# A change to a kernel

A Trainium2 kernel in raw Bass. Each change is traced through the code before it is run; then its result is given, and at the end why.

## The inputs

From the reference program:

~~~python
kernel_name = 'mk_gps_d1_gnn_r8_08c565'
~~~

The reference program's inputs, by name, type and shape:

~~~text
x: float32 [6250, 256]
src: int32 [100000]
dst: int32 [100000]
edge_attr_64: float32 [100000, 64]
node_vec1: float32 [6250, 1]
L0_gnn_W_self: float32 [256, 256]
L0_gnn_W_func: float32 [256, 256]
L0_gnn_W_att: float32 [1, 576]
L0_mix_Wq: float32 [256, 256]
L0_mix_bq: float32 [256]
L0_mix_Wk: float32 [256, 256]
L0_mix_bk: float32 [256]
L0_mix_Wv: float32 [256, 256]
L0_mix_bv: float32 [256]
L0_mix_Wo: float32 [256, 256]
L0_mix_bo: float32 [256]
L0_mix_W1: float32 [256, 1024]
L0_mix_b1: float32 [1024]
L0_mix_W2: float32 [1024, 256]
L0_mix_b2: float32 [256]
L0_mix_ln1_g: float32 [256]
L0_mix_ln1_b: float32 [256]
L0_mix_ln2_g: float32 [256]
L0_mix_ln2_b: float32 [256]
L0_ffn_router_w1: float32 [256, 128]
L0_ffn_router_b1: float32 [128]
L0_ffn_router_w2: float32 [128, 6]
L0_ffn_router_b2: float32 [6]
L0_ffn_expert_w1: float32 [6, 256, 256]
L0_ffn_expert_b1: float32 [6, 256]
L0_ffn_expert_w2: float32 [6, 256, 256]
L0_ffn_expert_b2: float32 [6, 256]
L0_ffn_expert_w3: float32 [6, 256, 256]
L0_ffn_expert_b3: float32 [6, 256]
~~~

## The kernel

This version passes the check below. Parts that the changes do not touch are left out, as marked.

~~~python
from contextlib import ExitStack
import concourse.bass as bass
from concourse import mybir
F32 = mybir.dt.float32
I32 = mybir.dt.int32
U32 = mybir.dt.uint32
BF16 = mybir.dt.bfloat16
F32R = mybir.dt.float32r
ALU = mybir.AluOpType
ACT = mybir.ActivationFunctionType
AX = mybir.AxisListType
N, D = 6250, 256
E, ED = 100000, 64
R = 125
GROUP = 2 * R
GROUPS = N // GROUP
BLOCKS = N // R
# ... lines 18 to 23 left out
RUN = 17
RUNS = STEPS // RUN
# ... lines 26 to 28 left out
RIN = [(RUNS + 2 - k) // 3 for k in range(3)] + [0]
# ... lines 30 to 39 left out
EXPERTS = 6
# ... lines 41 to 47 left out
LN = 6
CBUF = 4
WIN = BLOCKS + RUN - 1
WINDOW = [(max(0, RUN * k - BLOCKS + 1), min(RUN * k + RUN, LISTS)) for k in range(RUNS)]
# ... lines 52 to 57 left out
GIN = [(GROUPS + LN - 1 - k) // LN for k in range(LN)]
KB, PB, KK = 5, 3, (0, 1)
HELD = 4
KEY_GROUPS = list(range(GROUPS - HELD, GROUPS)) + list(range(GROUPS - HELD))
KV = [-36, -36, -35, -34, -33, -32, -31, -28, -25, -22, -19, -16, -11, -7, -3, 1] + [6 + 6 * i for i in range(GROUPS - 16)]
KIN = [len([q for q in range(HELD, GROUPS) if q % KB == k]) for k in range(KB)]
# ... lines 64 to 73 left out
SLOT = {p: n for n, p in enumerate(PRODUCTS)}
READ_BY = {"func": "scored", "index": "a_done", "blocks": "spread"}
XB = 4
# ... lines 77 to 80 left out
TOUT = [(GROUPS + XB - 1 - k) // XB for k in range(XB)]
# ... lines 82 to 84 left out
T = 128
JT = T // 128
BACK = 6
PACK = 9
EPACK = 7
PARTS = (9, 10, 6)
ROUTE0 = (None, 0, 11)
RANKS_IN = (6, 1, 1)
TILES = tuple((2 * GROUP * n + EXPERTS * (T - 1)) // T for n in PARTS)
GROUP0 = tuple(sum(PARTS[:k]) for k in range(len(PARTS)))
TILE0 = tuple(sum(TILES[:k]) for k in range(len(PARTS)))
ALL_TILES = sum(TILES)
PART_OF = [k for k, n in enumerate(PARTS) for _ in range(n)]
TPART = [k for k, n in enumerate(TILES) for _ in range(n)]
FILLS = tuple(-(-T * n // (128 * (GROUPS - 1))) for n in TILES)
class Own:
    def __init__(self, eng, sem, per, group):
        self.eng, self.sem, self.per, self.group, self.k = eng, sem, per, group, 0
# ... lines 103 to 107 left out
    def end(self):
        assert self.k == self.per, (self.k, self.per)
def freed(eng, sem, count):
    if not (isinstance(count, int) and count <= 0):
        eng.wait_ge(sem, count)
# ... lines 113 to 117 left out
def build(nc, x, src, dst, attr, wselfT, wfuncT, wfunc, att_nodes, att_edge, wq, wk, wv, wo, w1, w2,
          bq, b1, bkv, rowvecs, rw1, rb1, rw2, rb2, ew1, ew2, ew3, eb1, eb2, eb3, out):
    assert STEPS >= LISTS + BLOCKS - 1 and QS * CS == STEPS
    ctx = ExitStack()
    with ctx:
        def sb(name, shape, dt=F32, stack=ctx):
            return stack.enter_context(nc.sbuf_tensor(name, shape, dt))
        sems = {}
        def s(name):
            if name not in sems:
                sems[name] = ctx.enter_context(nc.semaphore(name))
            return sems[name]
        xn_rows = nc.dram_tensor("xn_rows", (N, D), F32).ap()
        xnT_d = nc.dram_tensor("xnT_d", (GROUPS, 128, 2 * GROUP), F32).ap()
        mix_rows = nc.dram_tensor("mix_rows", (N, D), F32).ap()
        func_rows = nc.dram_tensor("func_rows", (N, ROW), F32).ap()
        ew_d = nc.dram_tensor("ew_d", (LISTS, R), F32).ap()
        blk_d = nc.dram_tensor("blk_d", (STEPS,), I32).ap()
        rel_d = nc.dram_tensor("rel_d", (STEPS, R), BF16).ap()
# ... lines 137 to 144 stand in the diff
        ident = sb("ident", [128, 128])
        bmask = sb("bmask", [128, 128])
        iota_r = sb("iota_r", [R, R])
        iota_e = sb("iota_e", [R, EXPERTS])
# ... lines 149 to 153 left out
        iota_p = sb("iota_p", [128, 1])
        iota_h = sb("iota_h", [R, BLOCKS])
# ... lines 156 to 159 left out
        rb2_bc = sb("rb2_bc", [R, EXPERTS])
# ... lines 161 to 164 left out
        eb_c = sb("eb_c", [128, 2, EXPERTS, 2])
        wself_s = sb("wself_s", [128, 2, D])
        rw1_s = sb("rw1_s", [128, 2, 128])
        rw2_s = sb("rw2_s", [128, EXPERTS])
        attn_c = sb("attn_c", [128, 2, 2])
        sc = sb("sc", [R, BLOCKS])
        blk_pk = sb("blk_pk", [1, GROUPS * PACK], I32)
        acc = sb("acc", [R, BLOCKS * (D + 1)])
        accv = acc[:].rearrange("p (b n) -> p b n", n=D + 1)
        def early(k, n=LROW):
            return acc[0:QS, k * (LROW + 4):k * (LROW + 4) + n]
        src_i, dst_i, src_f, dst_f, rel_l = early(0).bitcast(I32), early(1).bitcast(I32), early(2), early(3), early(4)
# ... lines 177 to 181 left out
        spread = acc[0:BLOCKS, after_reset:after_reset + CS * QS // 2].bitcast(BF16)
        after_spread = after_reset + CS * QS // 2 + 1
        s2_c = acc[0:BLOCKS, after_spread:after_spread + 2 * R].rearrange("p (k n) -> p k n", k=2)
        after_c = after_spread + 2 * R
        s2_b = acc[0:BLOCKS, after_c:after_c + 192].bitcast(BF16).rearrange("p (k n) -> p k n", k=PART)
# ... lines 187 to 190 left out
        assert after_gates + 6 * D + PART * 3 * D // 2 <= BLOCKS * (D + 1)
        tabs = acc[0:QS, after_s2:after_s2 + 8 * CS].rearrange("p (k n) -> p k n", k=8)
        tab_i = acc[0:QS, after_s2 + 80:after_s2 + 80 + 2 * CS].bitcast(I32).rearrange("p (k n) -> p k n", k=2)
        pre = acc[0:QS, after_s2 + 100:after_s2 + 100 + TABLES * CS].rearrange("p (k n) -> p k n", k=TABLES)
        gates = acc[0:RUNS, after_s2 + 140:after_s2 + 140 + (TABLES + 2 + 4) * RUN].rearrange("p (k n) -> p k n", n=RUN)
# ... lines 196 to 203 stand in the diff
            size = 1
            for a in shape[1:]:
                size *= a
# ... lines 207 to 220 left out
        mv_all = sb("mv_all", [R, BLOCKS, 2])
        rstd_all, nmr, r1 = sb("rstd_all", [R, BLOCKS]), sb("nmr", [R, BLOCKS]), sb("r1", [R, BLOCKS])
# ... lines 223 to 226 left out
        assert all(n_xT[g % XB].offset == k_xT[q].offset and n_x[g % LN].offset == k_x[q].offset for q, g in enumerate(KEY_GROUPS[:HELD]))
# ... lines 228 to 235 left out
        blocks_oh = w(14, [QS, CS, BLOCKS])
# ... lines 237 to 242 left out
        NB = 2 * max(PARTS)
        per = work[0:R, 512 * 14:512 * 16]
        rden, have = per[:, 0:BLOCKS], per[:, 50:100]
        nm_b = sb("nm_b", [R, BLOCKS])
# ... lines 247 to 249 left out
        rt_i = per[:, 450:550].rearrange("p (b k) -> p b k", k=2).bitcast(I32)
# ... lines 251 to 263 left out
        ring = wexp[0:R, :].rearrange("p (t n) -> p t n", n=ROW)
        LATE = 3 * EXPERTS * 2 * D
        wexpv = wexp[:, 0:LATE].rearrange("p (l e c n) -> p l e c n", l=3, e=EXPERTS, c=2)
        rx = wexp[0:R, LATE:LATE + 8 * NB].rearrange("p (k n) -> p k n", k=8)
        r_cum = wexp[0:R, LATE + 200:LATE + 200 + NB * EXPERTS]
        r_e = wexp[0:R, LATE + 400:LATE + 400 + 4 * EXPERTS].rearrange("p (k n) -> p k n", k=4)
        te_f = wexp[0:1, LATE + 430:LATE + 430 + EPACK * EPACK]
        six = wexp[0:R, LATE + 490:LATE + 490 + EXPERTS]
        tri, ones = wexp[0:R, LATE + 500:LATE + 500 + R], wexp[0:R, LATE + 630:LATE + 630 + R]
        assert 8 * NB <= 200 and NB * EXPERTS <= 200 and LATE + 630 + R <= RING * ROW
# ... lines 274 to 276 left out
        blk_row = wexp[0:1, 2640:2640 + STEPS].bitcast(I32)
        blk_f = wexp[0:1, 3500:3500 + STEPS]
        blk_s = wexp[0:1, 4360:4360 + GROUPS * PACK]
        assert FB * 2 * ROW <= 1600 and 4360 + GROUPS * PACK <= RING * ROW
# ... lines 281 to 296 left out
        a_src = sb("a_src", [R, QS, CS], I32, stack=place)
# ... lines 298 to 300 left out
        onehot = sb("onehot", [R, AHEAD, R], stack=place)
        place.close()
# ... lines 303 to 309 stand in the diff
                                                             .rearrange("p (c n) -> p c n", c=2) for k in range(2)]
        o_in = [g_all[0:R, 11 + k] for k in range(4)]
        o_out = [g_all[0:R, 15, k] for k in range(2)]
        b3_bc = g_all[:, 16:19].rearrange("p a j n -> p (a j) n")
# ... lines 314 to 317 left out
        bank = [ctx.enter_context(nc.psum_tensor(f"bank{i}", [128, 512], F32)) for i in range(8)]
# ... lines 319 to 322 left out
        def ph(b):
            return bank[b][:, :].rearrange("p (c n) -> p c n", c=2)
        def apart(eng, name):
            eng.sem_inc(s(name), 1)
        def blocks_of_part(p):
            return range(2 * GROUP0[p], 2 * (GROUP0[p] + PARTS[p]))
        def after_tile(k):
            p = TPART[k]
# ... lines 331 to 343 stand in the diff
            return [(k, n + LEAD - RUN * k) for k in range(max(0, (n + LEAD) // RUN - 1), min(RUNS, (n + LEAD) // RUN + 1))]
        def mix_at(n):
# ... lines 346 to 355 left out
        def _(sp):
            def load(sem, dst_, src_):
                sp.dma_start(dst_, src_).then_inc(s(sem), 16)
            def load_rows(sem, dst_, src_):
                for a, b in ((0, SPLIT), (SPLIT, R)):
                    sp.dma_start(dst_[a:b], src_[a:b]).then_inc(s(sem), 16)
            with nc.allow_non_contiguous_dma(reason="one index of each pair of edge tiles"):
                load("dlast_in", dlast[:], dst.rearrange("(p k e) -> p k e", k=KEYS, e=R)[:, :, R - 1:R]
                     .rearrange("p k e -> p (k e)"))
            cols = lambda t: t.rearrange("(c p) n -> p c n", p=128)
            def x_in(g):
                freed(sp, s("turned"), g - LN + 1)
                load_rows(f"group_in{g % LN}", n_x[g % LN], rows_of(x, g))
            def columns_out(g):
                sp.wait_ge(s("columns"), g + 1)
                load(f"tiles_out{g % XB}", xnT_d[g], n_xT[g % XB].rearrange("p c n -> p (c n)"))
            attr_v = attr.rearrange("(c p q k) f -> c q p k f", p=R, q=PIECES, k=EDGES)
            def attr_in(p):
                freed(sp, s("attr_used"), p - 1)
                load_rows(f"attr_in{p % 2}", attr_s[:, p % 2], attr_v[p // PIECES][p % PIECES])
            def ew_out(c):
                sp.wait_ge(s("attr_used"), PIECES * (c + 1))
                freed(sp, s("ew_out"), 16 * c)
                load("ew_out", ew_d[CHUNK * c:CHUNK * (c + 1)].rearrange("t e -> (t e)").rearrange("(p k) -> p k", p=R), ew_c[:, c % 2])
            def mix_weights(k):
                if k >= LOADS_MIX - 4:
                    a = k - LOADS_MIX + 4
                    load("w2_in", rv[:, a, :], rowvecs[(1, 2, 4, 5)[a]:(1, 2, 4, 5)[a] + 1, :].to_broadcast([R, D]))
                else:
                    to, src_ = ((wo_s[:], cols(wo)), (bv_r[:], bkv[:, D:2 * D]), (wq_s[:], cols(wq)), (w1_s[:], cols(w1)), (w2_s[:], cols(w2)),
                                (bq_c[:], bq), (b1_c[:], b1),
                                (rb2_bc[:], rb2.to_broadcast([R, EXPERTS])), (rb1_c[:], rb1), (eb_c[:, 0], eb1), (eb_c[:, 1], eb2),
                                (wself_s[:], cols(wselfT)), (rw1_s[:], cols(rw1)), (rw2_s[:], rw2))[k]
                    load("w2_in", to, src_)
# ... lines 390 to 402 left out
            for g in range(GROUPS):
# ... lines 404 to 409 left out
                if g == 6:
                    sp.wait_ge(s("blk_out"), 16)
                    load("blk_in", blk_row, blk_d[None, :])
                    sp.wait_ge(s("consts"), CONSTS)
# ... lines 414 to 435 left out
            def run_in(k):
# ... lines 437 to 439 left out
                load(f"run_in{h}", rowt[:, h, 0:R], reset_d[RUN * k:RUN * (k + 1)])
                load(f"run_in{h}", ctab[:, h], gate_d[0:2, RUN * k:RUN * (k + 1)].rearrange("(o k) z -> o k z", o=1))
                load(f"run_in{h}", frel[:, h], gate_d[2:3, RUN * k:RUN * (k + 1)].to_broadcast([R, RUN]))
                load(f"run_in{h}", row_of[:, h], gate_d[3:4, RUN * k:RUN * (k + 1)].to_broadcast([WIN, RUN]))
                sp.wait_ge(s("ew_out"), 16 * ((min(RUN * k + RUN, LISTS) - 1) // CHUNK + 1))
                load(f"run_in{h}", ew_w[0:b - a, h], ew_d[a:b])
            def kv_in(q):
                g = KEY_GROUPS[q]
                sp.wait_ge(s(f"tiles_out{g % XB}"), 16 * (g // XB + 1))
                if q == HELD:
                    sp.wait_ge(s("turned"), GROUPS - HELD)
                elif q < HELD + KB:
                    was = KEY_GROUPS[q - KB]
                    sp.wait_ge(s(f"tiles_out{was % XB}"), 16 * TOUT[was % XB])
                freed(sp, s("kv_ps"), 2 * (q - KB + 1))
                load(f"kv_in{q % KB}", k_xT[q % KB].rearrange("p c n -> p (c n)"), xnT_d[g])
                freed(sp, s("kv_sum"), q - KB + 1)
                load_rows(f"kv_in{q % KB}", k_x[q % KB], rows_of(x, g))
            kv_in(HELD)
            sp.wait_ge(s("gates"), 4)
            load("tables_out", by_run(gate_d), gates[:, TABLES + 2:, :])
# ... lines 461 to 467 left out
            def mix_in(g):
# ... lines 469 to 471 left out
                load("m_xnT", xnT_in.rearrange("p c n -> p (c n)"), xnT_d[g])
            def x_again(g):
# ... lines 474 to 476 left out
                load_rows("m_x_in", m_xs[g % 2], rows_of(x, g))
            def xn_out(g):
                sp.wait_ge(s("xn_made"), 2 * (GROUPS - HELD + g + 1))
                load_rows("xn_out", rows_of(xn_rows, g), m_xs[g % 2])
            def mix_out(g):
                sp.wait_ge(s("m_out"), g + 1)
                load_rows("m_stored", rows_of(mix_rows, g), m_o)
            fill_v = [t.rearrange("(g a p) d -> g p a d", a=FILLS[p], p=128) for p, t in enumerate(sorted_d)]
# ... lines 485 to 491 stand in the diff
                        kv_in(q)
                for p in range(FIRST + 2, ALL_PIECES):
# ... lines 494 to 503 left out
                for k in range(LOADS_MIX):
# ... lines 505 to 517 left out
            def group_in(g):
                freed(sp, s("c_t"), g - CBUF + 1)
                freed(sp, s("c_x1"), g - CBUF + 1)
                load(f"group_in{g % CBUF}", c_xnT[g % CBUF].rearrange("p c n -> p (c n)"), xnT_d[g])
                for to, rows in ((c_xn, xn_rows), (c_x2, mix_rows)):
                    load_rows(f"group_in{g % CBUF}", to[g % CBUF], rows_of(rows, g))
# ... lines 524 to 527 left out
            group_in(0)
            group_in(1)
            sp.wait_ge(s("stepped"), STEPS)
            sp.wait_ge(s("summed"), STEPS)
            group_in(2)
            group_in(3)
            load("b3_in", b3_bc.rearrange("p e n -> p (e n)"), eb3.rearrange("e n -> (e n)")[None, :].to_broadcast([128, EXPERTS * D]))
            for g in range(4, GROUPS):
                group_in(g)
                for n in range(2 * (g - 4), min(2 * (g - 3), LOADS_LATE)):
                    load("wexp_in", wexpv[:, n // EXPERTS, n % EXPERTS], cols((ew1, ew2, ew3)[n // EXPERTS][n % EXPERTS]))
            def tile_in(k):
                p = TPART[k]
# ... lines 541 to 553 stand in the diff
            sp.wait_ge(s("filled"), 16 * len(PARTS) * (GROUPS - 1))
            sp.wait_ge(s("c_t"), GROUPS)
            for k in range(5):
                tile_in(k)
# ... lines 558 to 568 stand in the diff
        def _(pool):
            own = Own(pool, s("pool_own"), 0, 0)
            iota = dict(allow_small_or_imprecise_dtypes=True)
            pool.iota(iota_k[:], [[1, KEYS]], base=0, channel_multiplier=KEYS, **iota).then_inc(s("consts"), 1)
            pool.iota(iota_q, [[1, QS]], base=0, channel_multiplier=0, **iota).then_inc(s("consts"), 1)
            pool.iota(iota_s[:], [[1, CS]], base=0, channel_multiplier=CS, **iota).then_inc(s("consts"), 1)
            pool.memset(ones_p[:], 1.0).then_inc(s("consts"), 1)
            pool.memset(ones_row[:], 1.0).then_inc(s("consts"), 1)
            pool.iota(iota_t[:], [[1, EPACK * EPACK]], base=0, channel_multiplier=0, **iota).then_inc(s("consts"), 1)
# ... lines 578 to 580 left out
            pool.affine_select(out=ident[:], in_=ident[:], compare_op=ALU.not_equal, fill=1.0, base=0,
                               pattern=[[-1, 128]], channel_multiplier=1).then_inc(s("consts"), 1)
            bm = bmask[:].rearrange("p (b k) -> p b k", k=HEAD)
            own.did(pool.affine_select(out=bm, in_=bm, compare_op=ALU.is_ge, fill=0.0, base=0,
                                       pattern=[[-HEAD, 128 // HEAD], [0, HEAD]], channel_multiplier=1))
            own.settle()
            pool.affine_select(out=bm, in_=bm, compare_op=ALU.is_ge, fill=0.0, base=HEAD - 1,
                               pattern=[[HEAD, 128 // HEAD], [0, HEAD]],
                               channel_multiplier=-1).then_inc(s("consts"), 1)
            pool.iota(iota_r[:], [[1, R]], base=0, channel_multiplier=0, **iota).then_inc(s("consts"), 1)
            pool.iota(iota_e[:], [[1, EXPERTS]], base=0, channel_multiplier=0, **iota).then_inc(s("consts"), 1)
            pool.memset(zrow, 0.0).then_inc(s("consts"), 1)
            pool.memset(eps_d[:], 1e-6).then_inc(s("consts"), 1)
            pool.memset(ones_c[:], 1.0).then_inc(s("consts"), 1)
            pool.iota(iota_w[:], [[0, 1]], base=1 - BLOCKS, channel_multiplier=RUN, **iota).then_inc(s("consts"), 1)
            own.did(pool.memset(before[:], -1.0))
# ... lines 597 to 602 stand in the diff
                for d_, s_ in ((src_i, src), (dst_i, dst)):
                    pool.indirect_dma_start(d_[:, c * R:(c + 1) * R], None,
                                            s_.rearrange("(t e) -> t e", e=R), at).then_inc(s("sd_in"), 16)
            def step_rows(n):
                freed(pool, s("stepped"), n - RING + 1)
                pool.indirect_dma_start(ring[:, n % RING, :], None, func_rows,
                                        bass.IndirectOffsetOnAxis(ap=a_src[:, n // CS, n % CS:n % CS + 1], axis=0)
                                        ).then_inc(s(f"rows_in{n // RUN % 3}"), 16)
            pool.wait_ge(s("a_done"), 4)
            pool.wait_ge(s("tab_dve"), TAB_DVE["packed"])
            for k in range(FB):
# ... lines 614 to 641 stand in the diff
                return pe.matmul(o, l, r, start=first, stop=last_, **kw)
            pe.wait_ge(s("tab_dve"), TAB_DVE["lists"])
            pe.wait_ge(s("consts"), 4)
# ... lines 645 to 655 left out
            pe.wait_ge(s("consts"), CONSTS)
# ... lines 657 to 686 left out
            for i in range(GROUPS + 1):
# ... lines 688 to 696 left out
                if i == BLOCKS_AT:
                    pe.wait_ge(s("tab_dve"), TAB_DVE["blocks"])
                    for c in range(CS):
                        if c % JH == 0:
                            bank_read("blocks", 0, c // JH)
                        last = pe.transpose(its_bank("blocks", 0, c // JH)[0:BLOCKS, c % JH * QS:(c % JH + 1) * QS], blocks_oh[:, c, :],
# ... lines 703 to 705 left out
            pe.transpose(bank[2][0:BLOCKS, 0:R], sc[:], ident[0:R, 0:R]).then_inc(s("look_ps"), 1)
# ... lines 707 to 714 left out
            pe.wait_ge(s("a_done"), 4)
            pe.wait_ge(s("s2_spread"), 2 * PART)
            pe.wait_ge(s("tab_dve"), TAB_DVE["tabs"])
# ... lines 718 to 724 stand in the diff
                freed(pe, s("phi"), 2 * q + j - len(KK) + 1)
                to = bank[KK[(2 * q + j) % len(KK)]][0:R, 0:D]
                for c in range(2):
                    mm(to, k_xT[q % KB][:, c, j * R:(j + 1) * R], wk_s[:, c, :], c == 0, False, skip_group_check=True)
                mm(to, ones_p[0:PART, 0:R], bk_q, False, True, skip_group_check=True).then_inc(s("kv_ps"), 1)
            def kv_sum(q):
                if q >= HELD:
                    pe.wait_ge(s("xn_made"), 2 * (q - HELD + 1))
                for j in range(2):
                    pe.wait_ge(s("phi"), 2 * q + j + 1)
                    for c in range(2):
                        last = mm(bank[6][:, c * D:(c + 1) * D], k_x[q % KB][:, j, c * 128:(c + 1) * 128], p_phi[q % PB][:, j, :],
                                  False, q == GROUPS - 1 and j == 1, skip_group_check=True)
# ... lines 738 to 742 left out
            def kv_whole():
                pe.wait_ge(s("affine"), 4)
                pe.wait_ge(s("w2_in"), 16 * LOADS_MIX)
                for c in range(2):
                    h = slice(c * 128, (c + 1) * 128)
# ... lines 748 to 790 left out
            def down(g, j, q):
# ... lines 792 to 796 left out
                if q == 3:
                    mm(pr_(0)[:, j, :], ones_p[0:PART, 0:R], b2_q, False, True, skip_group_check=True).then_inc(s("m_d"), 1)
# ... lines 799 to 809 left out
            def ends(k):
# ... lines 811 to 858 left out
            def self_part(g):
                k = g % CBUF
                freed(pe, s("c_r"), 2 * (g - 1))
                pe.wait_ge(s(f"group_in{k}"), 32 * GIN[k] + 80 * (g // CBUF + 1))
# ... lines 863 to 866 left out
            def norm_turn(g):
                pe.wait_ge(s("c_normed"), 2 * (g + 1))
# ... lines 869 to 886 left out
            def ranks(p):
# ... lines 888 to 893 left out
                mm(to[0:R, 272:272 + EXPERTS], ones, r_e[:, 0, :], True, True).then_inc(s("r_ps"), 1)
# ... lines 895 to 908 left out
            def choose(k):
                p = TPART[k]
                if p not in experts:
                    pe.wait_ge(s("slots"), p + 1)
# ... lines 913 to 917 left out
            def tile_turn(k):
                pe.wait_ge(s(f"kv_in{k % 3}"), 48 * KIN[k % 3] + 16 * (k // 3 + 1))
# ... lines 920 to 934 left out
            def layer2(k):
# ... lines 936 to 942 left out
                last.then_inc(s("g_h2"), 1)
# ... lines 944 to 952 left out
            pe.wait_ge(s("wexp_in"), 16 * LOADS_LATE)
# ... lines 954 to 969 left out
        def _(act):
# ... lines 971 to 982 left out
            act.wait_ge(s("consts"), CONSTS)
# ... lines 984 to 1000 left out
            for i in range(GROUPS + 3):
# ... lines 1002 to 1009 left out
                if i == BLOCKS_AT + 2:
                    act.wait_ge(s("tab_pe"), TAB_PE["blocks"])
                    for h in range(2):
                        act.activation(spread[:, h * JH * QS:(h + 1) * JH * QS],
                                       bank[ROTATION[SLOT["blocks", 0, h] % len(ROTATION)]][0:BLOCKS, 0:JH * QS], ACT.Copy).then_inc(s("spread"), 1)
# ... lines 1015 to 1020 left out
            def kv_parts(q):
                if q >= HELD:
                    act.wait_ge(s(f"kv_in{q % KB}"), 48 * ((q - HELD) // KB + 1))
# ... lines 1024 to 1099 left out
            for n in range(-LEAD, STEPS):
                for g in kv_at(n):
                    kv_parts(g)
                for g, at in mix_at(n):
                    if at == 1 and g == 0:
                        act.wait_ge(s("w2_in"), 16 * LOADS_MIX)
# ... lines 1106 to 1130 left out
            def row_norm(g):
                act.wait_ge(s("c_mean"), g + 1)
                for j in range(2):
                    b = 2 * g + j
                    act.activation(accv[:, b, 0:D], c_x1[g % 3][:, j], ACT.Identity, bias=nm_b[:, b:b + 1],
                                   scale=rstd_b[:, b:b + 1]).then_inc(s("c_normed"), 1)
# ... lines 1137 to 1145 left out
            def route_exp(p):
                n = 2 * PARTS[p]
                act.wait_ge(s("r_dve"), 3 * p + 1)
                act.activation(r_pr[:, 0:n * EXPERTS], r_pr[:, 0:n * EXPERTS], ACT.Exp).then_inc(s("r_act"), 1)
# ... lines 1150 to 1167 left out
            def turned(k):
                act.wait_ge(s("g_T"), k + 1)
                freed(act, s("g_h1"), k - 1)
                act.activation(g_xT[k % 2][:, :, 0:T], ph(0)[:, :, 0:T], ACT.Copy).then_inc(s("g_xT"), 1)
# ... lines 1172 to 1179 left out
            def relu2(k):
                act.wait_ge(s("g_h2"), k + 1)
# ... lines 1182 to 1188 left out
            def act_expert(k):
                p = TPART[k]
                if p not in chosen:
                    act.wait_ge(s("slots"), p + 1)
# ... lines 1193 to 1210 left out
        def _(v):
            t = Own(v, s("tab_own"), 0, 0)
            def p1_statistics(g):
                own = Own(v, s("p1a_own"), 2, g)
                v.wait_ge(s(f"group_in{g % LN}"), 32 * (g // LN + 1))
# ... lines 1216 to 1231 left out
            def list_keys():
                v.wait_ge(s("dlast_in"), 16)
                v.wait_ge(s("consts"), 3)
# ... lines 1235 to 1286 left out
            def blocks_of_steps():
                v.tensor_tensor(blocks_oh, iota_h[0:QS, None, :].to_broadcast([QS, CS, BLOCKS]),
                                tabs[:, 3, :, None].to_broadcast([QS, CS, BLOCKS]), ALU.is_equal).then_inc(s("tab_dve"), 1)
# ... lines 1290 to 1326 left out
            def index_rows():
# ... lines 1328 to 1331 left out
                v.tensor_tensor(rel_l.rearrange("p (c e) -> p c e", e=R), dst_f.rearrange("p (c e) -> p c e", e=R),
                                tabs[:, 4, :, None].to_broadcast([QS, CS, R]), ALU.subtract).then_inc(s("l_done"), 1)
# ... lines 1334 to 1400 left out
            for g in range(GROUPS):
# ... lines 1402 to 1406 left out
                if g == 1:
                    v.wait_ge(s("consts"), CONSTS)
# ... lines 1409 to 1500 left out
            def m_last(g):
                v.wait_ge(s("m_affine"), 2 * (g + 1))
                v.wait_ge(s("m_xx"), 2 * (g + 1))
                v.tensor_tensor(m_o, m_o, m_x, ALU.add).then_inc(s("m_out"), 1)
            def one_hot(k, piece):
                v.wait_ge(s("rel_in"), 16 * (k + 1))
                part = rel_oh[:].rearrange("p (q n) -> p q n", q=4)[:, piece, :]
                v.tensor_scalar(part, part, iota_p[:], None, ALU.is_equal).then_inc(s("k_dve"), 1)
# ... lines 1509 to 1511 left out
            def of_source(k):
                v.wait_ge(s("k_dve"), scored(k, "u0"))
                v.wait_ge(s(f"rows_in{k % 3}"), 16 * RUN * (k // 3 + 1))
                v.tensor_tensor(k_u[:], k_u[:], ring[:, RUN * (k % 3):RUN * (k % 3 + 1), D + 1], ALU.add).then_inc(s("k_dve"), 1)
            def rows_of_edges(k):
                v.wait_ge(s(f"run_in{k % 2}"), 80 * (k // 2 + 1))
                v.tensor_scalar(sel[:, k % 2, :], row_of[:, k % 2, :], iota_p[0:WIN], None, ALU.is_equal).then_inc(s("k_dve"), 1)
# ... lines 1519 to 1545 left out
            def moved(k):
# ... lines 1547 to 1549 left out
                v.scalar_tensor_tensor(k_cm[:], frel[:, k % 2, :], iota_p[0:R], k_moved, ALU.is_equal, ALU.mult).then_inc(s("k_dve"), 1)
# ... lines 1551 to 1633 left out
            for n in range(-LEAD, STEPS):
# ... lines 1635 to 1642 left out
                if n == KV_END + 2:
                    v.wait_ge(s("w2_in"), 16 * LOADS_MIX)
# ... lines 1645 to 1670 left out
            v.tensor_scalar(tri, iota_r[:], iota_p[0:R], None, ALU.is_gt).then_inc(s("have"), 1)
# ... lines 1672 to 1676 left out
            def rows(g):
                freed(v, s("c_normed"), 2 * (g - 2))
                v.wait_ge(s(f"group_in{g % CBUF}"), 32 * GIN[g % CBUF] + 80 * (g // CBUF + 1))
# ... lines 1680 to 1693 left out
                v.scalar_tensor_tensor(c_x1[g % 3], c_x1[g % 3], 0.0, c_x2[g % CBUF], ALU.max, ALU.add).then_inc(s("c_x1"), 1)
# ... lines 1695 to 1704 left out
            def keep_logits(g):
# ... lines 1706 to 1708 left out
                v.tensor_tensor(lg_b[:, 2 * g:2 * g + 2, :],
                                bank[3 + 4 * (g % 2)][0:R, 256:272].rearrange("p (j n) -> p j n", j=2)[:, :, 0:EXPERTS],
                                rb2_bc[:, None, :].to_broadcast([R, 2, EXPERTS]), ALU.add).then_inc(s("c_lg"), 1)
# ... lines 1712 to 1723 left out
            def route_scores(p):
                v.wait_ge(s("c_lg"), GROUP0[p] + PARTS[p])
# ... lines 1726 to 1772 left out
            def route_starts(p):
                v.wait_ge(s("r_ps"), p + 1)
                o.did(v.tensor_scalar(r_e[:, 1, :], bank[RANKS_IN[p]][0:R, 272:272 + EXPERTS], 1.0 / T, (T / 2 - 0.5) / T,
# ... lines 1776 to 1783 left out
                o.did(v.tensor_scalar(r_e[:, 3, :], r_e[:, 3, :], float(T), None, ALU.mult))
                o.did(v.tensor_scalar(te_f, iota_t[:], r_e[0:1, 2, 0:1], None, ALU.is_ge))
                o.settle()
            def route_tiles(p):
                o.did(v.tensor_tensor(wide(p, r_pr), bank[RANKS_IN[p]][0:R, 280:280 + count(p) * EXPERTS]
                                      .rearrange("p (b k) -> p b k", k=EXPERTS), each(p, r_e[:, 3, :]), ALU.add))
                o.settle()
                for e in range(1, EXPERTS - 1):
                    o.did(v.scalar_tensor_tensor(te_f, iota_t[:], r_e[0:1, 2, e:e + 1], te_f, ALU.is_ge, ALU.add))
                    o.settle()
            def route_slots(p):
# ... lines 1795 to 1802 left out
                o.settle()
                o.did(v.tensor_copy(te_i[:, p * EPACK:(p + 1) * EPACK], te_p))
                for k in range(2):
# ... lines 1806 to 1811 stand in the diff
                if 0 <= i - 1 < GROUPS:
                    rows(i - 1)
# ... lines 1814 to 1819 stand in the diff
                    route_best(0, 1)
                    route_counts(0)
                    route_weights(0)
# ... lines 1823 to 1828 stand in the diff
                if p not in picked:
                    _, picked[p] = nc.values_load_multi_w_load_instructions(
                        te_i[:, p * EPACK:(p + 1) * EPACK], engines=[mybir.EngineType.DVE], min_val=0, max_val=(1 << 24) - 1,
                        skip_runtime_bounds_check_because="seven counts of five comparisons each, packed by route_slots")
                z = k - TILE0[p]
                return bass.ds(((picked[p][z % EPACK] >> (3 * (z // EPACK))) & 7).with_bounds(min_val=0, max_val=EXPERTS - 1), 1)
# ... lines 1835 to 1845 stand in the diff
                v.tensor_scalar(o_out[b % 2], accv[:, b, 0:D], std_b[:, b:b + 1], mv_b[:, b, 0:1], ALU.mult,
                                ALU.add).then_inc(s("o_x1"), 1)
                v.wait_ge(s("o_x1"), 2 * b + 1)
                v.scalar_tensor_tensor(o_out[b % 2], o_in[b % 4][:, 0], rt_w[:, b, 0:1], o_out[b % 2], ALU.mult,
                                       ALU.add).then_inc(s("o_x1"), 1)
# ... lines 1851 to 1856 stand in the diff
                              ).then_inc(s(done), 1)
            v.wait_ge(s("wexp_in"), 16 * LOADS_LATE)
            for i in range(-3, ALL_TILES):
                if i + 3 < ALL_TILES:
                    stage(i + 3, 0, g_w1, "g_h1", "g_w1")
                if 0 <= i + 2 < ALL_TILES:
                    stage(i + 2, 1, g_w2, "g_h2", "g_w2")
# ... lines 1864 to 1871 stand in the diff
                        route_scores(p)
                    if z == 2:
# ... lines 1874 to 1888 left out
            for b in last_blocks():
# ... lines 1890 to 1892 left out
def lay_out(i):
# ... lines 1894 to 1896 left out
    col = lambda b: c(b.reshape(-1, 128).T)
    return dict(
        x=a["x"], src=a["src"], dst=a["dst"], attr=a["edge_attr_64"],
        wselfT=c(a["L0_gnn_W_self"].T), wfuncT=c(a["L0_gnn_W_func"].T), wfunc=a["L0_gnn_W_func"],
# ... lines 1901 to 1908 left out
        eb1=c(a["L0_ffn_expert_b1"].reshape(EXPERTS, 2, 128).transpose(2, 0, 1)),
        eb2=c(a["L0_ffn_expert_b2"].reshape(EXPERTS, 2, 128).transpose(2, 0, 1)), eb3=a["L0_ffn_expert_b3"],
    )
def kernel(**inputs):
# ... lines 1913 to 1916 left out
    args = [nc.dram_tensor(f"in_{n}", arrays[n].shape, mybir.dt.from_np(arrays[n].dtype), kind="ExternalInput").ap()
# ... lines 1918 to 1922 left out
~~~

## The check

Each version is built for the chip and then run in the instruction-level simulator with its race detector on. The run must end, and the outputs must be finite and agree with the reference within bounds. A version can fail by a data race, a semaphore race, a deadlock, NaN or inf, wrong values, a read of memory that it has not written, or a refusal by the build. The simulator fills memory that was never written with NaN and refuses most reads of bytes that still belong to an earlier tile. The race detector takes semaphore waits and drains, with what follows from them, as order. Queue order serves between TensorE's matmuls and transposes, except in the row-tile case below; on another engine it does not order a compute instruction's write after an earlier compute instruction's read, whatever the distance. It also counts as data races, when nothing orders them, two engines on one PSUM bank and 32-partition quadrant, reads included; two matmuls from different row tiles of one tiling mode into one bank and quadrant; and two Pool instructions in which different Q7 cores both read or both write the same 16 partitions, the cores being counted from each operand's start partition. A wait on an engine's compute instruction covers its earlier compute instructions. Most reads of SBUF or PSUM bytes last written under another tensor's name are refused, padding included.

## Change 1, to the kernel above

~~~diff
--- before.py
+++ after.py
@@ -137,8 +137,9 @@
         reset_d = nc.dram_tensor("reset_d", (STEPS, R), F32).ap()
         pre_d = nc.dram_tensor("pre_d", (TABLES, 1 + STEPS), F32).ap()
         gate_d = nc.dram_tensor("gate_d", (4, STEPS), F32).ap()
-        sorted_d = [nc.dram_tensor(f"sorted_d{p}", (n * (GROUPS - 1) * 128, D), F32).ap() for p, n in enumerate(FILLS)]
-        y_d = [nc.dram_tensor(f"y_d{p}", (T * n, D), F32).ap() for p, n in enumerate(TILES)]
+        sorted_d = [nc.dram_tensor(f"sorted_d{p}", (n * (GROUPS - 1) * 128, D + 1), F32).ap() for p, n in enumerate(FILLS)]
+        y_first = nc.dram_tensor("y_first", (T * TILES[0], D), F32).ap()
+        y_d = nc.dram_tensor("y_d", (T + 2 * N, D), F32).ap()
         def rows_of(t, g):
             v = t.rearrange("(g j p) d -> g p j d", j=2, p=R)
             return v[bass.ds(g, 1)].rearrange("g p j d -> (g p) j d")
@@ -196,8 +197,9 @@
         dlast = sb("dlast", [LISTS // KEYS, KEYS], I32)
         mark = sb("mark", [RUNS, 1])
         before = sb("before", [TABLES, 1])
-        spare = sb("spare", [128, 3 * D])
-        m_x, zrow = spare[0:R, 0:2 * D].rearrange("p (j n) -> p j n", j=2), spare[:, 2 * D:3 * D]
+        spare = sb("spare", [128, 3 * D + 1])
+        m_x, zrow = spare[0:R, 0:2 * D].rearrange("p (j n) -> p j n", j=2), spare[:, 2 * D:3 * D + 1]
+        ids, id_i = sb("ids", [R, BLOCKS]), sb("id_i", [128, 8], I32)
         work = sb("work", [128, 16 * 512])
         def w(k, shape, n=1):
             v = work[0:shape[0], 512 * k:512 * (k + n)]
@@ -303,7 +305,7 @@
         place = ExitStack()
         g_all = sb("g_all", [128, 19, 2, D], stack=place)
         g_x, g_xT, g_h1 = ([g_all[:, a + k] for k in range(n)] for a, n in ((0, 3), (3, 2), (5, 2)))
-        g_h2, g_y = ([g_all[:, a + k] for k in range(2)] for a in (7, 9))
+        g_h2, g_y = [g_all[:, 7 + k] for k in range(2)], [g_all[:, 9 + k // 2, k % 2] for k in range(4)]
         c_xn, c_x2 = ([w(2 * a, [R, 2, D]), w(2 * a + 1, [R, 2, D])] + [g_all[0:R, 3 + 2 * a + k] for k in range(2)]
                       for a in (1, 2))
         c_xnT = [w(k, [128, 2, GROUP]) for k in range(2)] + [g_all[:, 3 + k].rearrange("p j n -> p (j n)")[:, 0:2 * GROUP]
@@ -331,13 +333,21 @@
             if p == 0:
                 return []
             b = blocks_of_part(p - 1)
+            if p == 1:
+                return [b[j] for j in range(len(b)) if k == TILE0[1] + BACK + 3 + 2 * j]
             z, m = k - TILE0[p] - BACK, TILES[p] - BACK
             return [] if z < 0 else [b[a] for a in range(z * len(b) // m, (z + 1) * len(b) // m)]
         def last_blocks():
             return blocks_of_part(len(PARTS) - 1)
-        assert all(TILES[p] - BACK >= 2 * PARTS[p - 1] for p in range(1, len(PARTS)))
+        def group_loads(k):
+            return 32 * GIN[k] + 80 * len(range(k, GROUPS, CBUF))
+        def block_loads(b):
+            return 64 * len(range(2 * PARTS[0] + (b - 2 * PARTS[0]) % 4, b + 1, 4))
+        def scattered(t):
+            return 16 * len(range(TILE0[1] + (t - TILE0[1]) % 4, t + 1, 4))
+        assert TILES[1] > BACK + 1 + 4 * PARTS[0] and TILES[2] - BACK >= 2 * PARTS[1]
         block = ctx.enter_context(nc.Block())
-        LOADS_MIX, LOADS_LATE, CONSTS = 18, 3 * EXPERTS, 17
+        LOADS_MIX, LOADS_LATE, CONSTS = 18, 3 * EXPERTS, 18
         def scored(k, what):
             return ORDER["dve" if what in BY_DVE else "pe"][k, what] if k >= 0 else 0
         def runs_at(n):
@@ -485,7 +495,7 @@
             def fills(i):
                 for p, n in enumerate(FILLS):
                     load("filled", fill_v[p][bass.ds(i, 1)].rearrange("g p a d -> (g p) a d"),
-                         zrow[:, None, :].to_broadcast([128, n, D]))
+                         zrow[:, None, :].to_broadcast([128, n, D + 1]))
             for n in range(-LEAD, STEPS):
                 for q in range(HELD + 1, GROUPS):
                     if n == KV[q - KB + 1]:
@@ -541,13 +551,20 @@
                 if k == TILE0[p]:
                     sp.wait_ge(s(f"sent{p}"), 16 * 4 * PARTS[p])
                 freed(sp, s("g_T"), k - 2)
+                freed(sp, s("g_id"), k - 2 - TILE0[1])
                 z = k - TILE0[p]
-                load(f"kv_in{k % 3}", g_x[k % 3][:, 0:JT], sorted_d[p][T * z:T * (z + 1)].rearrange("(j p) d -> p j d", p=128))
+                load(f"kv_in{k % 3}", g_x[k % 3].rearrange("p j n -> p (j n)")[:, 0:D + 1], sorted_d[p][T * z:T * (z + 1)])
             def tile_out(k):
                 sp.wait_ge(s("g_y"), k + 1)
-                load(f"tiles_out{k % 2}",
-                     y_d[TPART[k]][T * (k - TILE0[TPART[k]]):T * (k - TILE0[TPART[k]] + 1)]
-                     .rearrange("(j p) d -> p j d", p=128), g_y[k % 2][:, 0:JT])
+                load(f"tiles_out{k % 4}", y_first[T * k:T * (k + 1)], g_y[k % 4])
+            def block_in(b):
+                if b % 2 == 0 and b // 2 in GROUP0:
+                    done = TILE0[PART_OF[b // 2]] + TILES[PART_OF[b // 2]]
+                    for t in range(done - 4, done):
+                        sp.wait_ge(s(f"scattered{t % 4}"), scattered(t))
+                freed(sp, s("o_sum"), b - 3)
+                for k in range(2):
+                    load_rows(f"group_in{b % 4}", o_in[b % 4][:, k], y_d[T + N * k + R * b:T + N * k + R * (b + 1)])
             def block_out(b):
                 sp.wait_ge(s("o_sum"), b + 1)
                 load_rows(f"f_out{b % 2}", out[R * b:R * (b + 1)], o_out[b % 2])
@@ -558,11 +575,20 @@
             for k in range(ALL_TILES):
                 if k + 5 < ALL_TILES:
                     tile_in(k + 5)
-                tile_out(k)
+                if k < TILE0[1]:
+                    tile_out(k)
+                if k >= TILE0[2]:
+                    for b in after_tile(k + 2) if k + 2 < ALL_TILES else []:
+                        block_in(b)
                 for b in after_tile(k):
                     block_out(b)
-            for b in last_blocks():
+            ends = last_blocks()
+            for b in ends[0:4]:
+                block_in(b)
+            for b in ends:
                 block_out(b)
+                if b + 4 in ends:
+                    block_in(b + 4)
             for k in range(2):
                 sp.wait_ge(s(f"f_out{k}"), 32 * (FOUT[k] + BLOCKS // 2))
         @block.gpsimd
@@ -597,6 +623,7 @@
             pool.memset(eps_c[:], EPS).then_inc(s("consts"), 1)
             pool.iota(iota_p[:], [[0, 1]], base=0, channel_multiplier=1, **iota).then_inc(s("consts"), 1)
             pool.iota(iota_h[:], [[1, BLOCKS]], base=0, channel_multiplier=0, **iota).then_inc(s("consts"), 1)
+            pool.iota(ids[:], [[R, BLOCKS]], base=T, channel_multiplier=1, **iota).then_inc(s("consts"), 1)
             pool.wait_ge(s("tab_dve"), TAB_DVE["tabs"])
             for c in range(CS):
                 at = bass.IndirectOffsetOnAxis(ap=tab_i[:, 0, c:c + 1], axis=0)
@@ -614,28 +641,51 @@
                 pool.wait_ge(s(f"f_out{k}"), 32 * FOUT[k])
             for n in range(STEPS):
                 step_rows(n)
-            def send(p):
-                pool.wait_ge(s("filled"), 16 * len(PARTS) * (GROUPS - 1))
-                pool.wait_ge(s("slots"), p + 1)
-                pool.wait_ge(s("c_normed"), 2 * (GROUP0[p] + PARTS[p]))
-                for b in blocks_of_part(p):
-                    for k in range(2):
-                        pool.indirect_dma_start(sorted_d[p], bass.IndirectOffsetOnAxis(ap=rt_i[:, b, k:k + 1], axis=0),
-                                                accv[:, b, 0:D], None).then_inc(s(f"sent{p}"), 16)
-            def back(p):
-                done = TILE0[p] + TILES[p]
+            def send_one(p, b, k):
+                pool.indirect_dma_start(sorted_d[p], bass.IndirectOffsetOnAxis(ap=rt_i[:, b, k:k + 1], axis=0),
+                                        accv[:, b, :], None).then_inc(s(f"sent{p}"), 16)
+            def back_one(b, k):
+                freed(pool, s("o_sum"), b - 3)
+                pool.indirect_dma_start(o_in[b % 4][:, k], None, y_first,
+                                        bass.IndirectOffsetOnAxis(ap=rt_i[:, b, k:k + 1], axis=0)
+                                        ).then_inc(s(f"rows_in{b % 4}"), 16)
+            def scatter(t):
+                pool.wait_ge(s("g_y"), t + 1)
+                pool.wait_ge(s("g_id"), t + 1 - TILE0[1])
+                pool.indirect_dma_start(y_d, bass.IndirectOffsetOnAxis(ap=id_i[:, t % 8:t % 8 + 1], axis=0),
+                                        g_y[t % 4], None).then_inc(s(f"scattered{t % 4}"), 16)
+            pool.wait_ge(s("filled"), 16 * len(PARTS) * (GROUPS - 1))
+            pool.wait_ge(s("slots"), 1)
+            pool.wait_ge(s("c_normed"), 2 * PARTS[0])
+            pool.wait_ge(s("ids"), 1)
+            for b in blocks_of_part(0):
                 for k in range(2):
-                    pool.wait_ge(s(f"tiles_out{k}"), 16 * (TOUT[k] + (done + 1 - k) // 2))
-                for b in blocks_of_part(p):
-                    freed(pool, s("o_sum"), b - 3)
-                    for k in range(2):
-                        pool.indirect_dma_start(o_in[b % 4][:, k], None, y_d[p],
-                                                bass.IndirectOffsetOnAxis(ap=rt_i[:, b, k:k + 1], axis=0)
-                                                ).then_inc(s(f"rows_in{b % 4}"), 16)
-            for p in range(len(PARTS)):
-                send(p)
-            for p in range(len(PARTS)):
-                back(p)
+                    send_one(0, b, k)
+            pool.wait_ge(s("slots"), 2)
+            pool.wait_ge(s("c_normed"), 2 * (GROUP0[1] + PARTS[1]))
+            pool.wait_ge(s("ids"), 2)
+            for b in blocks_of_part(1):
+                send_one(1, b, 0)
+            pool.wait_ge(s("ids"), 3)
+            for b in blocks_of_part(1):
+                send_one(1, b, 1)
+            pool.wait_ge(s("slots"), 3)
+            pool.wait_ge(s("c_normed"), 2 * (GROUP0[2] + PARTS[2]))
+            for b in blocks_of_part(2):
+                send_one(2, b, 0)
+            for t in range(TILE0[1], ALL_TILES):
+                z = t - TILE0[1]
+                if z < BACK:
+                    if z == 0:
+                        pool.wait_ge(s("ids"), 4)
+                    for b in blocks_of_part(2)[2 * z:2 * z + 2]:
+                        send_one(2, b, 1)
+                elif z - BACK < 4 * PARTS[0]:
+                    if z == BACK:
+                        for q in range(4):
+                            pool.wait_ge(s(f"tiles_out{q}"), 16 * (TOUT[q] + (TILES[0] + 3 - q) // 4))
+                    back_one((z - BACK) // 2, (z - BACK) % 2)
+                scatter(t)
         @block.tensor
         def _(pe):
             def mm(o, l, r, first, last_, **kw):
@@ -718,7 +768,7 @@
             pe.wait_ge(s("tab_dve"), TAB_DVE["bias"])
             pe.wait_ge(s("wkv_in"), 32)
             for c in range(2):
-                mm(bank[6][:, c * D:(c + 1) * D], zrow[:, 0:128], zrow, True, False, skip_group_check=True)
+                mm(bank[6][:, c * D:(c + 1) * D], zrow[:, 0:128], zrow[:, 0:D], True, False, skip_group_check=True)
             def keys_part(q, j):
                 if j == 0 and q >= HELD:
                     pe.wait_ge(s(f"kv_in{q % KB}"), 48 * ((q - HELD) // KB + 1))
@@ -1806,6 +1856,15 @@
                     o.did(v.tensor_copy(blocks_in(p, rt_i)[:, :, k], row(p, 6 + k)))
                 o.settle()
                 v.sem_inc(s("slots"), 1)
+            def number_rows(p, second):
+                b = slice(2 * GROUP0[p], 2 * (GROUP0[p] + PARTS[p]))
+                if second:
+                    v.wait_ge(s(f"sent{p}"), 16 * 2 * PARTS[p])
+                    v.tensor_scalar(accv[:, b, D], accv[:, b, D], float(N), None, ALU.add).then_inc(s("ids"), 1)
+                elif p == 0:
+                    v.tensor_copy(accv[:, b, D], ids[:, b]).then_inc(s("ids"), 1)
+                else:
+                    v.tensor_copy(accv[:, b.start:, D], ids[:, b.start:]).then_inc(s("ids"), 1)
             for i in range(GROUPS + 5):
                 if 0 <= i - 2 < GROUPS:
                     mean_of_rows(i - 2)
@@ -1814,6 +1873,7 @@
                 if 0 <= i - 5 < GROUPS:
                     keep_logits(i - 5)
                 if i == PARTS[0] + 5:
+                    number_rows(0, False)
                     route_scores(0)
                     route_shares(0)
                     route_best(0, 0)
@@ -1823,6 +1883,7 @@
                     route_starts(0)
                     route_tiles(0)
                     route_slots(0)
+            number_rows(1, False)
             picked = {}
             def picked_expert(k):
                 p = TPART[k]
@@ -1835,11 +1896,17 @@
             v.wait_ge(s("b3_in"), 16)
             def tile_rows(k):
                 v.wait_ge(s("g_o"), k + 1)
-                freed(v, s(f"tiles_out{k % 2}"), 16 * (TOUT[k % 2] + k // 2))
-                v.tensor_tensor(g_y[k % 2][:, 0:JT], ph(6 + k % 2)[:, 0:JT], b3_bc[:, picked_expert(k), :].to_broadcast([128, JT, D]),
+                if k >= TILE0[1] + 4:
+                    v.wait_ge(s(f"scattered{k % 4}"), scattered(k - 4))
+                else:
+                    freed(v, s(f"tiles_out{k % 4}"), 16 * (TOUT[k % 4] + k // 4))
+                v.tensor_tensor(g_y[k % 4], ph(6 + k % 2)[:, 0], b3_bc[:, picked_expert(k), :].rearrange("p e n -> p (e n)"),
                                 ALU.add).then_inc(s("g_y"), 1)
             def combine(b):
-                v.wait_ge(s(f"rows_in{b % 4}"), 16 * RUN * RIN[b % 4] + 32 * (b // 4 + 1))
+                if b < 2 * PARTS[0]:
+                    v.wait_ge(s(f"rows_in{b % 4}"), 16 * RUN * RIN[b % 4] + 32 * (b // 4 + 1))
+                else:
+                    v.wait_ge(s(f"group_in{b % 4}"), group_loads(b % 4) + block_loads(b))
                 freed(v, s(f"f_out{b % 2}"), 32 * (FOUT[b % 2] + b // 2))
                 if b == 0:
                     v.wait_ge(s("rstd"), 3 * GROUPS + 1)
@@ -1851,6 +1918,10 @@
                 v.wait_ge(s("o_x1"), 2 * b + 2)
                 v.scalar_tensor_tensor(o_out[b % 2], o_in[b % 4][:, 1], rt_w[:, b, 1:2], o_out[b % 2], ALU.mult,
                                        ALU.add).then_inc(s("o_sum"), 1)
+            def row_numbers(k):
+                v.wait_ge(s(f"kv_in{k % 3}"), 48 * KIN[k % 3] + 16 * (k // 3 + 1))
+                v.tensor_scalar(id_i[:, k % 8:k % 8 + 1], g_x[k % 3].rearrange("p j n -> p (j n)")[:, D:D + 1], iota_p[:], None,
+                                ALU.max).then_inc(s("g_id"), 1)
             def stage(k, l, to, used, done):
                 freed(v, s(used), k - 1)
                 v.tensor_copy(to[k % 2], wexpv[:, l, picked_expert(k), :, :].rearrange("p e c n -> p (e c) n")
@@ -1864,8 +1935,14 @@
                 if i < 0:
                     continue
                 tile_rows(i)
+                if TILE0[1] <= i + 3 < ALL_TILES:
+                    row_numbers(i + 3)
                 for b in after_tile(i):
                     combine(b)
+                if i == 22:
+                    number_rows(1, True)
+                if i == 40:
+                    number_rows(2, True)
                 for p in range(1, len(PARTS)):
                     z = i - ROUTE0[p]
                     if z == 0:
~~~

### Trace

1. Hunks in order.
- DRAM: `sorted_d` rows widen to D+1. `y_d0` becomes `y_first`; parts 1 and 2 share `y_d` of T+2N rows.
- `spare` and `zrow` gain a column; `ids` and `id_i` are new.
- `g_y`: four half slots instead of two.
- `after_tile` gets a part 1 schedule; count helpers are added; CONSTS becomes 18.
- `fills`: width D+1.
- SP: `tile_in` loads 257 columns and waits `g_id`; `tile_out` runs for part 0 only; `block_in` is new.
- Pool: an `ids` iota, split sends, `back_one`, `scatter`.
- PE: `zrow[:, 0:D]`.
- DVE: `number_rows`, `row_numbers`, new waits in `tile_rows` and `combine`.

2. Constants. GROUPS is 25. TILES are 5262//128 = 41, 5762//128 = 45 and 3762//128 = 29, so TILE0 = (0, 41, 86) and ALL_TILES = 115. FILLS is (2, 2, 2), so each `sorted_d` has 6144 rows, above 45·128 = 5760. The new assert reads 45 > 6+1+36 = 43 and 23 >= 20, which holds. TOUT is (7, 6, 6, 6).

3. New column: who writes it? `ids[:, b]` = 128 + 125b + p, from Pool, counted by the 18th `consts`. The largest is 6377, exact in fp32. DVE waits CONSTS at `g == 1`. `number_rows(0, False)` covers blocks 0..17, and `number_rows(1, False)` covers 18..49 through `b.start:`. Pool waits `ids` 1 or 2 before sending `accv[:, b, :]`. ScalarE writes only columns 0:D, so it does not overlap. The earlier reader of column D is in left-out lines.

4. Does the second numbering overwrite a column being sent? `number_rows(1, True)` waits `sent1 >= 320`; part 1 has 20 first sends of 16, which is 320. Part 2 waits 192 for 12 sends. Pool issues the second sends only after `ids` 3 and 4. The chain DVE → `ids` 2 → Pool → DMA → DVE also orders the in-place read after its earlier write. Closed.

5. `g_x` columns 0:257 run into half j=1 of the same 512-element slot, unused while JT = 1. `tile_in(k)` reuses slot k-3 and waits `g_id >= k-2-41`, exactly the count after `row_numbers(k-3)`. The `kv_in` wait in DVE matches PE's expression, and the next load on that semaphore cannot start before `g_id`. Closed.

6. `g_y` slots: rows 9 and 10 of `g_all`, two halves each, below `o_in` at 11. Tile 40 waits `tiles_out0` at 7+10, the stores of tiles 0..36. Tile 44 waits 7+11, which includes tile 40. Tile 45 waits `scattered(41)` = 16 on `scattered1`. Tile 114 waits `scattered(110)`. Every reuse follows the transfer that last read the slot.

7. `id_i` has eight columns. `row_numbers(i+3)` overwrites the column of tile i-5; `tile_rows(i-1)` already waited `scattered(i-5)`. For i = 46 that is tile 41. Closed. The operation takes the maximum with `iota_p` and writes int32 from exact integers, so zero-filled rows receive id p and real rows keep an id of at least 128.

8. Deadlock between Pool and DVE? Pool at t=47 waits for all part 0 stores: 11, 10, 10, 10 beyond TOUT, matching `(41+3-q)//4`. `back_one(b, 1)` is issued at t = 48+2b, after `scatter(47+2b)`, which needs DVE iteration 47+2b. `combine(b)` runs at i = 50+2b: 50, 68 for b=9, 84 for b=17. `back_one(b)` needs `combine(b-4)` at 42+2b. No cycle. SP's `tile_in(41)` at k=36 needs `sent1` 640, which follows DVE iteration 22; `tile_in(86)` at k=81 needs `sent2` 384, issued before `scatter(46)`. The exact iteration that emits `slots` 2 and 3 is left out.

9. `block_in`. Block 18 first appears in `after_tile(93)` (z=1, 20//23 = 0 to 40//23 = 1), so SP loads it at k=91 after waiting for scatters 82..85. Those four waits cover all of part 1, since each residue's chain is serial. The slot is free at `o_sum >= b-3`. Each block adds 64 to `group_in{b%4}`, and `block_loads(18)` = 64 over `group_loads(2)`. At the end `block_in(38)` waits scatters 111..114. Counts agree.

10. Does each scatter write rows no other unfinished scatter writes? Within one DMA the indices are unique: padding gives p, real rows unique ids. Between DMAs they need not be. Every padding row on partition p goes to `y_d` row p, whatever the tile. Part 1 has 5000 real rows, 39.06 tiles, in 45 tiles; six experts each round up, typically about three tiles more, so empty tiles at the tail are expected. Part 2 has 3000 rows, 23.4 tiles, in 29. Two neighbouring empty tiles both write all of rows 0..127; a last partial tile and the empty one after it overlap too.

11. What orders `scatter(t)` and `scatter(t+1)`? In `scatter(t+1)` itself Pool waits only `g_y >= t+2` and `g_id`. DVE, before tile t+1, waits `scattered(t-3)`. Nothing waits `scattered(t)` before `scatter(t+1)`. Same Pool queue is not an order: the Trainium skill's DMA page says two DMAs through one engine or queue are not ordered and the completion semaphore is the ordering available. The semaphores are four by t%4, so three neighbours may be in flight with tile t. This is a write after write to the same DRAM bytes without order.

12. Does it matter that rows 0..127 are never read? `block_in` reads from row T upwards, so values stay right. The check, however, lists DRAM among raced memory and asks only whether the accesses are ordered. The sends to `sorted_d` also overlap in time, but slots give each a distinct row, so their passing does not excuse shared rows.

13. `block_in` for part 1 also reads `y_d` while part 2 scatters run; by row the two are disjoint, since part 2 ids are blocks 38..49 or padding. A detector that bounds an indirect write by the whole tensor would object here as well.

14. Others. `zrow[:, 0:D]` keeps the matmul at 256 columns. `fills` reads 257 columns, all memset. SBUF grows by under 300 bytes per partition. Expert slices of `b3_bc` flatten to [128, 256], matching `ph(...)[:, 0]`. These close.

15. Weighing: counts, slots and deadlock checks close, and results should be correct. The one fault found is unordered scatters of padding rows into the same first 128 rows of `y_d`, expected whenever a part leaves a tile empty. Its report depends on the detector following indirect DRAM writes by row, so a pass remains plausible. Forecast: a data race on `y_d`.

Verdict before the run: it fails with a data race (chance of passing: 46 in 100).

### Result

The version failed with a data race.

~~~text
RaceCondition: Single-core race (core 0)
WRITE(y_d) without proper synchronization with prior op WRITE(y_d) that updates scattered1 to 16, but this WRITE only waited on scattered1 >= 0. Both are SDMA packets (numbered per (queue, engine) ring, over the whole run, in the order their producers registered them): prior is packet #960 on SWDGE queue 0 (qPoolDynamic) engine 0; current is packet #963 on SWDGE queue 0 (qPoolDynamic) engine 0: same ring (engine 0), but no packet from #960 up to (not including) #963 carries DMB or WB, and a bit on the later packet itself orders nothing before it. Remedy: DMB or WB on the earlier packet (or one [cut]
Prior Instruction I-6137 :  PL DMACopy out=[dt.float32@y_d_set:[[256, 12628], [1, 256]]] in=[dt.float32@g_all_set+4864:[[9728, 128], [1, 256]], dt.int32@id_i_set+1:[[8, 128], [1, 1]], R[Pool_last_index_6135]] queue=qPoolDynamic mode=Copy oob_is_err=True cce_op=AluOpType.bypass single_packet=False ant_dge_precooked=False  update:S[scattered1]+=16
Current Instruction I-6148 :  PL DMACopy out=[dt.float32@y_d_set:[[256, 12628], [1, 256]]] in=[dt.float32@g_all_set+5120:[[9728, 128], [1, 256]], dt.int32@id_i_set+2:[[8, 128], [1, 1]], R[Pool_last_index_6146]] queue=qPoolDynamic mode=Copy oob_is_err=True cce_op=AluOpType.bypass single_packet=False ant_dge_precooked=False  update:S[scattered2]+=16
~~~

## Trying a fix

Steps 10 and 11 found it: packets #960 and #963 belong to `scatter(41)` and `scatter(42)`, sharing `y_d` padding rows; the message is cut after its remedy. `scatter` has to wait for its predecessor's full count, which keeps the numbering and the shared tensor.

~~~diff
--- before.py
+++ after.py
@@ -651,4 +651,6 @@
                                         ).then_inc(s(f"rows_in{b % 4}"), 16)
             def scatter(t):
+                if t > TILE0[1]:
+                    pool.wait_ge(s(f"scattered{(t - 1) % 4}"), scattered(t - 1))
                 pool.wait_ge(s("g_y"), t + 1)
                 pool.wait_ge(s("g_id"), t + 1 - TILE0[1])
~~~

Tile 42 now waits `scattered1` at 16, and every later scatter waits likewise, so no two writes of `y_d` are in flight together. The awaited DMA is already issued, so no cycle arises; the next increment of that semaphore follows the wait on Pool. The remaining risk is `block_in` of part 1 reading `y_d` beside part 2 scatters: rows are disjoint, but a whole-tensor footprint would be reported next. The overlapping sends to `sorted_d` suggest tracking by row. Chance of passing: 79 in 100.

The patched version passed the check.

The run confirms that the added wait removes the reported race and brings no deadlock; it was not run on a chip. The message is cut inside its remedy, not after it. The patch cures the fault but orders more than needed: it chains all 74 scatters, also neighbours that share no padding partition. Numbering, shared `y_d` and the four `scattered` semaphores stay. The printed code shows no second place to mend.

## Why change 1 failed

Two DMA writes that may touch one row need an order between them, such as a wait on the earlier one's completion semaphore; sharing a ring does not by itself order them. The rule is in the message and on the Trainium skill's DMA page. Before the change, `tile_out` stored each tile to its own rows of `y_d[TPART[k]]`, so padding never met padding.

On a chip, only rows below `T` collide, and `block_in` reads from `T` upward, so by the code only the checker objects.

The trace in hindsight. Steps 10 and 11 decided it, and they hold on the shared rows and the missing wait. Step 12 is false in one point: the check as printed does not list DRAM among raced memory; only the message shows that writes to `y_d` are tracked.

Step 10 expected empty tiles at the tail; the message fits the first two scatters, so that place was not needed. No run shows the indices, so which rows the two scatters share is read from the code. Step 13's doubt about a whole-tensor detector is answered by the pass: in the patched version `block_in` of part 1 still reads `y_d` with no order against some part 2 scatters. Step 15 is false in one point: the report did not depend on tracking by row, since a detector that took the whole tensor would object to unordered scatters too. Steps 3 and 8 left the old reader of column D and the emission of `slots` 2 and 3 to left-out lines.

To carry over. When a change scatters padding rows through an index to dummy rows, check that scatters in flight together name different dummy rows, or that the later of two that may share a row is ordered behind the completion of the earlier one, for example by a wait for the full count of its completion semaphore, even if nothing reads those rows.
